# A change to a kernel

A Trainium2 kernel in Tile for eight cores. Each change is traced through the code before it is run; then its result is given, and at the end why.

## The kernel

This version passes the check below. Parts that the changes do not touch are left out, as marked.

~~~python
import itertools
import concourse.bass as bass
from concourse import mybir
from concourse.libnrt import ArmIdentity, get_dma_mask_from_physical
from concourse.masks import make_identity
BF = mybir.dt.bfloat16
F32 = mybir.dt.float32
U32 = mybir.dt.uint32
ACT = mybir.ActivationFunctionType
OP = mybir.AluOpType
AX = mybir.AxisListType
ds = bass.ds
C = 96
NB = 16
BW = 2048
NS = 8
SW = 4096
NRES = 0
GROUP = [list(range(8))]
PHYS = {ArmIdentity(k, n=128).logical: k for k in range(128)}
TAPS = [(4, 0, 0)] + [(3 * (a + 1) + (b + 1), a, b) for a in (-1, 0, 1) for b in (-1, 0, 1) if (a, b) != (0, 0)]
def input_shard_spec():
    return {"x": (("core_a", "core_b"), None, "hbm", None)}
def _ap(t):
    return t.ap() if hasattr(t, "ap") and callable(getattr(t, "ap")) else t
def kernel(tc, ins, outs):
    nc = tc.nc
    x, out = ins["x"], outs[0]
    pid = nc.partition_id()
    par = pid % 2
    npar = 1 - par
    base = (pid // 2) * 2
    wp_cm = tc.sbuf_pool(name="wp", bufs=1)
    wp = wp_cm.__enter__()
    xfp = [wp.tile([128, BW], BF, name=f"xf{i}") for i in range(NB)]
    xf = [t[:C, :] for t in xfp]
    xw_loc = [nc.dram_tensor(f"xw_loc{p}", [64, 6144], BF) for p in range(8)]
    xw_all = nc.dram_tensor("xw_all", [8, 8, 64, 6144], BF)
    ctxd = [nc.dram_tensor(f"ctxd{i}", [4, 32, 1536], BF) for i in range(NB)]
    ixd = [nc.dram_tensor(f"ixd{t}", [4, 3, 32], U32) for t in range(4)]
    wxd = [nc.dram_tensor(f"wxd{t}", [4, 3, 32], F32) for t in range(4)]
    bcd = [nc.dram_tensor(f"bcd{i}", [8, 512], BF) for i in range(NB)]
    ud = [nc.dram_tensor(f"ud{i}", [C, BW], BF) for i in range(NB)]
    ydd = [nc.dram_tensor(f"ydd{i}", [C, BW], BF) for i in range(NB - NRES)]
    oall = [nc.dram_tensor(f"oall{i}", [8, C, BW], BF) for i in range(NB)]
    sums = wp.tile([C, 2], F32, name="sums")
    ident = wp.tile([128, 128], BF, name="ident")
    Gm = wp.tile([C, C], F32, name="Gm")
    mhalf = wp.tile([C, 1], F32, name="mhalf")
    nc.gpsimd.memset(mhalf[:], -0.5)
    make_identity(nc, ident[:])
    def ld(name, ap, shape, eng=nc.sync):
        t = wp.tile(shape, BF, name=name)
        eng.dma_start(out=t[:], in_=ap)
        return t
    def col(name, key, eng=nc.sync):
        return ld(name, ins[key].rearrange("(c o) -> c o", o=1), [C, 1], eng)
    Wq, Wk, Wv, Wp = (ld(n, ins["L0_conv_" + n][:, :], [C, C], nc.scalar) for n in ("Wq", "Wk", "Wv", "Wp"))
# ... lines 59 to 62 left out
    tapw = wp.tile([C, 2, 9], BF, name="tapw")
# ... lines 64 to 69 left out
    xp6 = wp.tile([6, 2, C], BF, name="xp6")
    dtT = wp.tile([6, 2, C], BF, name="dtT")
    xpT = wp.tile([C, 2, 2], BF, name="xpT")
    dtb = wp.tile([C, 2], BF, name="dtb")
    alog = wp.tile([C, 2], BF, name="alog")
    dsk = wp.tile([C, 2], BF, name="dsk")
    for d, sel in ((0, par), (1, npar)):
        xpw = ins["L1_conv_x_proj_w"][ds(sel, 1), :, :]
        nc.sync.dma_start(out=xp6[:, d, :], in_=xpw[:, 0:6, :].rearrange("o r c -> (o r) c"))
        nc.sync.dma_start(out=xpT[:, d, :], in_=xpw[:, 6:8, :].rearrange("o r c -> c (o r)"))
        nc.sync.dma_start(out=dtT[:, d, :], in_=ins["L1_conv_dt_proj_w"][ds(sel, 1), :, :].rearrange("o c r -> (o r) c"))
        nc.sync.dma_start(out=dtb[:, d:d + 1], in_=ins["L1_conv_dt_proj_b"][ds(sel, 1), :].rearrange("o c -> c o"))
        nc.sync.dma_start(out=alog[:, d:d + 1], in_=ins["L1_conv_A_logs"][ds(sel * C, C), :])
        nc.sync.dma_start(out=dsk[:, d:d + 1], in_=ins["L1_conv_Ds"][ds(sel * C, C)].rearrange("(c o) -> c o", o=1))
    l0_cm = tc.sbuf_pool(name="l0", bufs=1)
    l0 = l0_cm.__enter__()
    wt = [l0.tile([C, 32, 64], BF, name=f"q{i}") for i in range(NB)]
    dg = [l0.tile([C, 32], BF, name=f"dg{i}") for i in range(NB)]
    idx = [l0.tile([C, 4], U32, name=f"ix{t}") for t in range(4)]
    wT = [l0.tile([C, 4], F32, name=f"wT{t}") for t in range(4)]
    sel3 = l0.tile([C, 32], BF, name="sel3")
    GT = [l0.tile([C, 6144], BF, name=f"G{k}") for k in range(2)]
    ev1 = wp.tile([C, 8, 2], F32, name="ev1")
    mxf = l0.tile([C, 512], BF, name="mxf")
    def gn_finish(tag, every, ps):
        tot = wp.tile([C, 2], F32, name=f"tot{tag}")
        nc.vector.tensor_tensor(tot[:], every[:, ds(base, 1), :].rearrange("c o f -> c (o f)"), every[:, ds(base + 1, 1), :].rearrange("c o f -> c (o f)"), OP.add)
        nc.tensor.matmul(ps, Gm[:], tot[:], start=True, stop=True)
        me = wp.tile([C, 2], F32, name=f"me{tag}")
        nc.vector.tensor_copy(me[:], ps)
        v = wp.tile([C, 1], F32, name=f"v{tag}")
        nc.vector.tensor_tensor(v[:], me[:, 0:1], me[:, 0:1], OP.mult)
        nc.vector.tensor_tensor(v[:], me[:, 1:2], v[:], OP.subtract)
        nc.vector.tensor_scalar(v[:], v[:], 0.0, 1e-5, OP.max, OP.add)
        rs = wp.tile([C, 1], F32, name=f"rs{tag}")
        nc.gpsimd.tensor_tensor(rs[:], v[:], mhalf[:], OP.pow)
        nb = wp.tile([C, 1], F32, name=f"nb{tag}")
        nc.vector.scalar_tensor_tensor(nb[:], me[:, 0:1], -1.0, rs[:], OP.mult, OP.mult)
        return rs, nb
    with tc.sbuf_pool(name="s2", bufs=1) as s2, tc.psum_pool(name="ps2", bufs=2) as ps2, tc.manual_schedule(
        engines={mybir.EngineType.PE, mybir.EngineType.Activation, mybir.EngineType.DVE}
    ):
        dall = s2.tile([C, 8, 2, 512], BF, name="dall")
        d32 = s2.tile([C, 512], F32, name="d32")
        dsl = s2.tile([C, 2, 512], BF, name="dsl")
        S = s2.tile([128, 4096], F32, name="S")
        def small(rows, cols):
            return ps2.tile([C, C], F32, name="w", bufs=1)[:rows, :cols]
        def tr(name, src):
            ps = small(C, C)
            nc.tensor.matmul(ps, src, ident[:C, :C], start=True, stop=True)
            t = wp.tile([C, C], BF, name=name)
            nc.vector.tensor_copy(t[:], ps)
            return t
        def mm(name, lhsT, rhs, shape, scale=1.0, dt=BF):
            ps = small(*shape)
            nc.tensor.matmul(ps, lhsT, rhs, start=True, stop=True)
            t = wp.tile(shape, dt, name=name)
            nc.vector.tensor_scalar(t[:], ps, scale, None, OP.mult)
            return t
        Pg = s2.tile([32, 32, 3], BF, name="Pg")
        nc.vector.tensor_copy(Pg[:], ident[:32, :32].rearrange("p (a o) -> p a o", o=1).to_broadcast([32, 32, 3]))
        pgv = Pg[:].rearrange("p a b -> p (a b)")
        psg = small(C, C)
        nc.tensor.matmul(psg, pgv, pgv, start=True, stop=True)
        nc.vector.tensor_scalar(Gm[:], psg, 1.0 / (3 * 65536.0), None, OP.mult)
        WqT, WkT, WvT = tr("WqT", Wq[:]), tr("WkT", Wk[:]), tr("WvT", Wv[:])
# ... lines 137 to 140 left out
        bsum = s2.tile([C, 1], BF, name="bsum")
# ... lines 142 to 144 left out
        lepf = s2.tile([C, 9], F32, name="lepf")
        nc.vector.tensor_copy(lepf[:], lepw[:])
        Lt = wp.tile([C, 9, C], BF, name="Lt")
        for t in range(9):
            nc.gpsimd.tensor_scalar(Lt[:, t, :], Wp[:], lepf[:, t:t + 1], None, OP.mult)
        AB = tuple(range(0, NB, 2)) + (13,)
        ND = NB - len(AB)
        bst = s2.tile([C, ND * 4, 6], F32, name="bst")
        acc = s2.tile([C, len(AB)], F32, name="acc")
        tot = ps2.tile([C, 512], F32, name="Q")
# ... lines 155 to 165 left out
        mv = s2.tile([C, 2], F32, name="mv")
        a2 = s2.tile([C, 2], F32, name="a2")
# ... lines 168 to 170 left out
        m2 = s2.tile([C, 1], F32, name="m2")
# ... lines 172 to 177 left out
        def maxpool(i):
            xv = xf[i].rearrange("c (r f) -> c r f", r=8)
            m1 = s2.tile([C, 4, 256], BF, name="m1", bufs=2)
            nc.vector.tensor_tensor(m1[:], xv[:, 0:4, :], xv[:, 4:8, :], OP.max)
            nc.vector.tensor_tensor(m1[:, 0:2, :], m1[:, 0:2, :], m1[:, 2:4, :], OP.max)
            nc.vector.tensor_tensor(m1[:, 0, :], m1[:, 0, :], m1[:, 1, :], OP.max)
            nc.vector.tensor_reduce(mxf[:, i * 32:(i + 1) * 32], m1[:, 0, :].rearrange("c (w k) -> c w k", k=8), AX.X, OP.max)
        NM = 2
# ... lines 186 to 188 left out
        def lepe(i, u):
            xu = wt[i][:, u * 8:(u + 1) * 8, :].rearrange("c w (r k) -> c r w k", r=8)
            L = ps2.tile([C, 8, 8, 8], F32, name="L", bufs=3)
            for n, (t, a, b) in enumerate(TAPS):
                ro, rn = max(0, -a), 8 - abs(a)
                ko, kn = max(0, -b), 8 - abs(b)
                nc.tensor.matmul(L[:, ro:ro + rn, :, ko:ko + kn], Lt[:, t, :], xu[:, ro + a:ro + a + rn, :, ko + b:ko + b + kn], start=n == 0, stop=n == 8)
            xs = xf[i].rearrange("c (r f) -> c r f", r=8)[:, :, u * 64:(u + 1) * 64]
            nc.vector.scalar_tensor_tensor(xs, L[:].rearrange("c r w k -> c r (w k)"), bout[:], xs, OP.add, OP.add)
            Q = ps2.tile([C, 512], F32, name="Q")
            nc.tensor.matmul(Q[:].rearrange("c (w k) -> c w k", k=64), Mqk[:], wt[i][:, u * 8:(u + 1) * 8, :], start=True, stop=True)
            nc.scalar.activation(wt[i][:, u * 8:(u + 1) * 8, :], Q[:].rearrange("c (w k) -> c w k", k=64), ACT.Identity, bias=bqk[:])
        def similar(t):
            for blk in range(8):
                pp, rh = blk // 2, blk % 2
                ps = ps2.tile([128, 512], F32, name="sps")
                for n, (a, b) in enumerate(((0, 0), (0, 1), (1, 0))):
                    nc.tensor.matmul(ps[:], dsl[:, a, t * 128:(t + 1) * 128], dall[:, :, b, pp * 128 + rh * 64:pp * 128 + rh * 64 + 64], start=n == 0, stop=n == 2)
                nc.scalar.activation(S[:, blk * 512:(blk + 1) * 512], ps[:], ACT.Copy)
        def top(t):
            v8 = s2.tile([128, 8], F32, name="v8", bufs=2)
            i8 = l0.tile([128, 8], U32, name=f"i8_{t}")
            nc.vector.max(v8[:], S[:])
            yield
            nc.vector.max_index(i8[:], v8[:], S[:])
            yield
            nm = s2.tile([128, 1], F32, name="nm", bufs=2)
            nc.vector.tensor_scalar(nm[:], v8[:, 0:1], -1.0, None, OP.mult)
            w3 = l0.tile([128, 3], F32, name=f"w3_{t}")
            nc.scalar.activation(w3[:], v8[:, 0:3], ACT.Exp, bias=nm[:])
            ws = s2.tile([128, 1], F32, name="ws", bufs=2)
            nc.vector.tensor_reduce(ws[:], w3[:], AX.X, OP.add)
            nc.vector.reciprocal(ws[:], ws[:])
            nc.vector.tensor_scalar(w3[:], w3[:], ws[:], None, OP.mult)
            for b in range(4):
                nc.sync.dma_start(out=ixd[t][b].rearrange("k w -> w k"), in_=i8[b * 32:b * 32 + 32, 0:3])
                nc.sync.dma_start(out=wxd[t][b].rearrange("k w -> w k"), in_=w3[b * 32:b * 32 + 32, :])
            nc.sync.dma_start(out=idx[t][:], in_=ixd[t][:, :, :].rearrange("b k w -> (k w) b"))
            nc.sync.dma_start(out=wT[t][:], in_=wxd[t][:, :, :].rearrange("b k w -> (k w) b"))
            yield
        def norm1(i):
            o = wt[i][:].rearrange("c w (r k) -> c r w k", r=8)
            v = xf[i].rearrange("c (r w k) -> c r w k", r=8, k=8)
            if i % 4 == 1 or i == 8:
                nc.scalar.activation(o, v, ACT.Identity, scale=rs1[:], bias=nb1[:])
            else:
                eng = nc.vector if i in (0, 2) else nc.gpsimd
                eng.tensor_scalar(o, v, rs1[:], nb1[:], OP.mult, OP.add)
            nc.sync.dma_start(out=xw_loc[i // 2][(i % 2) * 32:(i % 2) * 32 + 32, :].rearrange("n (c p) -> c n p", c=C), in_=wt[i][:])
        with tc.collective(replica_groups=GROUP, shared_outs=[dall[:], xw_all[:, :, :, :]], sems=9) as cc:
            for i in range(4):
                norm1(i)
            units = iter([(i, u) for i in range(4) for u in range(4)])
            def spread_piece(p):
                inc = cc.remote_dma_broadcast_einops(xw_all[p], xw_loc[p][:, :], remote_sem=cc.sems[1 + p], repeat="R n f -> S R n f")
                cc.wait_inc(cc.sems[1 + p], inc, acquire=[xw_all[p]])
# ... lines 245 to 259 left out
        taps = s2.tile([C, 9], F32, name="taps")
        nc.vector.tensor_copy(tapw[:, 1, :], tapw[:, 0, ::-1])
        nc.vector.tensor_copy(taps[:], tapw[:, ds(par, 1), :].rearrange("c o t -> c (o t)"))
        Ct = wp.tile([C, 9, C], BF, name="Ct")
        def conv_tap(t):
            tmp = s2.tile([C, C], BF, name="ctmp", bufs=2)
            nc.vector.tensor_scalar(tmp[:], Win[:, 0, :], taps[:, t:t + 1], None, OP.mult)
            ps = small(C, C)
            nc.tensor.matmul(ps, tmp[:], ident[:C, :C], start=True, stop=True)
            nc.vector.tensor_copy(Ct[:, t, :], ps)
# ... lines 270 to 272 left out
        WzT = tr("WzT", Win[:, 1, :])
        wos = s2.tile([C, C], BF, name="wos")
        nc.vector.tensor_scalar(wos[:], Wo[:], scw[:], None, OP.mult)
        WoT = tr("WoT", wos[:])
        Wd = [mm(f"Wd{d}", xp6[:, d, :], dtT[:, d, :], [C, C]) for d in range(2)]
        LBC = wp.tile([C, 4 * 8], BF, name="LBC")
# ... lines 279 to 281 left out
        XBC = wp.tile([C, 2, C], BF, name="XBC")
        for q in range(2):
            nc.vector.tensor_copy(XBC[:, q, :], xpT[:, 1, q:q + 1].to_broadcast([C, C]))
        C96 = wp.tile([C, C], BF, name="C96")
        nc.vector.tensor_scalar(C96[:], ident[:C, :C], 96.0, -1.0, OP.mult, OP.add)
        dsum = wp.tile([C, 1], F32, name="dsum")
        nc.vector.tensor_tensor(dsum[:], dsk[:, 0:1], dsk[:, 1:2], OP.add)
        Ev = wp.tile([C, 16], BF, name="Ev")
        nc.vector.memset(Ev[:], 0.0)
        nc.vector.memset(Ev[:, 0:16:5], 1.0)
        Eb = wp.tile([4, 4, C], BF, name="Eb")
        nc.vector.tensor_copy(Eb[:], ident[:4, :4].rearrange("p (a o) -> p a o", o=1).to_broadcast([4, 4, C]))
        negA = wp.tile([C, 2], F32, name="negA")
        nc.scalar.activation(negA[:], alog[:], ACT.Exp)
        nc.vector.tensor_scalar(negA[:], negA[:], -1.0, None, OP.mult)
        cbf = wp.tile([C, 1], F32, name="cbf")
        nc.vector.tensor_copy(cbf[:], cb[:])
        dtbf = wp.tile([C, 2], F32, name="dtbf")
        nc.vector.tensor_copy(dtbf[:], dtb[:])
        onwf = wp.tile([C, 2], F32, name="onwf")
        nc.vector.tensor_copy(onwf[:, 0:1], onw[:])
        nc.vector.tensor_copy(onwf[:, 1:2], onb[:])
        for k in range(3):
            nc.vector.tensor_copy(sel3[32 * k:32 * k + 32, :], ident[32 * k:32 * k + 32, 32 * k:32 * k + 32])
        for i in range(6, NB):
            steps = iter(())
            if i in (7, 9, 11, 13):
# ... lines 309 to 312 left out
                    lepe(i, u)
                if u != 1:
                    next(steps, None)
    acc2 = wp.tile([C, 2, NB], F32, name="acc2")
    table = xw_all[:, :, :, :].rearrange("a r n f -> (a r n) f")
    with tc.sbuf_pool(name="s4", bufs=2) as s4, tc.psum_pool(name="ps4", bufs=1) as ps4:
        CS, CT, ST, SG, AV = {}, {}, {}, {}, {}
        def gather(i):
            nc.gpsimd.indirect_dma_start(out=GT[i % 2][:C, :], out_offset=None, in_=table, in_offset=bass.IndirectOffsetOnAxis(ap=idx[i // 4][:, i % 4:i % 4 + 1], axis=0))
        def mix(t):
            for i in range(4 * t, 4 * t + 4):
                nc.gpsimd.tensor_scalar(dg[i][:], sel3[:], wT[t][:, i % 4:i % 4 + 1], None, OP.mult)
        def context(i, n):
            g = GT[i % 2]
            ps = ps4.tile([128, 512], F32, name="cp")
            for j in range(4):
                nc.tensor.matmul(ps[32 * j:32 * j + 32, :], dg[i][:], g[:, j * 1536 + n * 512:j * 1536 + n * 512 + 512], start=True, stop=True)
            def copy():
                if n == 0:
                    CS[i] = s4.tile([128, 1536], BF, name="cs")
                nc.scalar.activation(CS[i][:, n * 512:(n + 1) * 512], ps[:], ACT.Copy)
                if n == 2:
                    load_ctx(i)
            return copy
        def load_ctx(i):
            ctx = s4.tile([C, 32, 64], BF, name="ctx")
            cs = CS.pop(i)
            nc.sync.dma_start(out=ctxd[i][:, :, :].rearrange("j w f -> (j w) f"), in_=cs[:])
            for j in range(4):
                nc.sync.dma_start(out=ctx[24 * j:24 * j + 24, :, :], in_=ctxd[i][j].rearrange("w (c p) -> c w p", p=64))
            CT[i] = ctx
        def scores(u):
            i, w0 = u // 2, (u % 2) * 16
            ctx = CT[i]
            S = ps4.tile([128, 8, 64], F32, name="S", bufs=2)
            for w in range(16):
                g, wi, pa = w // 4, (w % 4) // 2, w % 2
                nc.tensor.matmul(S[wi * 64:wi * 64 + 64, 2 * g + pa, :], wt[i][:, w0 + w, :], ctx[:, w0 + w, :], start=True, stop=True)
            ST[u] = [S]
        def centre(u):
            S = ST[u][0]
            mx = s4.tile([128, 8], F32, name="mx")
            nc.vector.tensor_reduce(mx[:], S[:], AX.X, OP.max)
            E = s4.tile([128, 8, 64], F32, name="E", bufs=1)
            nc.vector.tensor_tensor(E[:], S[:], mx[:].rearrange("p (a o) -> p a o", o=1).to_broadcast([128, 8, 64]), OP.subtract)
            ST[u][0] = E
        def expo(u):
            Eb16 = s4.tile([128, 8, 64], BF, name="Eb16", bufs=3)
            nc.scalar.activation(Eb16[:], ST[u][0][:], ACT.Exp)
            ST[u][0] = Eb16
        def values(u):
            ctx, w0 = CT[u // 2], (u % 2) * 16
            V = ps4.tile([128, 2, 512], F32, name="V")
            for m in range(8):
                nc.tensor.matmul(V[:, m // 4, (m % 4) * C:(m % 4) * C + C], ctx[:, w0 + 2 * m:w0 + 2 * m + 2, :].rearrange("c a k -> c (a k)"), Wvp[:], start=True, stop=True)
            vsb = s4.tile([128, 8, C], BF, name="vsb", bufs=3)
            ST[u].append(vsb)
            return lambda: nc.scalar.activation(vsb[:].rearrange("p (a m) c -> p a (m c)", a=2), V[:, :, :4 * C], ACT.Copy)
        def weights(u):
            Eb16 = ST[u][0]
            sm = s4.tile([128, 8], F32, name="sm")
            nc.vector.tensor_reduce(sm[:], Eb16[:], AX.X, OP.add)
            nc.vector.reciprocal(sm[:], sm[:])
            nc.gpsimd.tensor_tensor(Eb16[:], Eb16[:], sm[:].rearrange("p (a o) -> p a o", o=1).to_broadcast([128, 8, 64]), OP.mult)
        def transp(u):
            at = ST[u][0]
            aT = ps4.tile([128, 4, 128], BF, name="aT")
            for g in range(4):
                nc.tensor.transpose(aT[:, g, :], at[:, 2 * g:2 * g + 2, :].rearrange("p a k -> p (a k)"), ident[:])
            aTs = s4.tile([128, 4, 128], BF, name="aTs")
            nc.vector.tensor_copy(aTs[:], aT[:])
            ST[u].append(aTs)
        def apply(u):
            i, h2 = u // 2, u % 2
            _, vsb, aTs = ST.pop(u)
            if h2 == 0:
                SG[i] = s4.tile([C, 2, BW], BF, name="sg")
            avs = []
            for pa in range(2):
                av = ps4.tile([C, 8, 64], F32, name=f"av{pa}")
                for m in range(8):
                    nc.tensor.matmul(av[:, m, :], vsb[pa * 64:pa * 64 + 64, m, :], aTs[pa * 64:pa * 64 + 64, m // 2, (m % 2) * 64:(m % 2) * 64 + 64], start=True, stop=True)
                avs.append(av)
            AV[u] = avs
        def residual(u):
            i, h2 = u // 2, u % 2
            for pa, av in enumerate(AV.pop(u)):
                xv, sv = (z.rearrange("c (r m two k) -> c two m r k", r=8, two=2, k=8)[:, pa, h2 * 8:h2 * 8 + 8] for z in (xf[i], SG[i][:, 0, :]))
                nc.vector.tensor_tensor(sv, xv, av[:].rearrange("c m (r k) -> c m r k", r=8), OP.add)
            if h2 == 1:
                nc.gpsimd.tensor_copy(SG[i][:, 1, :], SG[i][:, 0, ::-1])
        def finish(i, part):
            if part == 0:
                nc.scalar.activation(xf[i], SG[i][:, ds(par, 1), :].rearrange("c o f -> c (o f)"), ACT.Identity, accum_out=acc2[:, 0, i:i + 1])
            else:
                nc.scalar.activation(SG[i][:, 1, :], SG[i][:, 0, :], ACT.Square, accum_out=acc2[:, 1, i:i + 1])
        NU = 2 * NB
        with tc.manual_schedule(engines={mybir.EngineType.PE, mybir.EngineType.Activation, mybir.EngineType.DVE, mybir.EngineType.Pool}):
            mix(0)
            for i in range(2):
                gather(i)
            for i in range(2):
                for n in range(3):
                    context(i, n)()
            scores(0)
            vc0 = values(0)
            for i in range(2):
                gate = s4.tile([1, 1], BF, name="gate")
                nc.gpsimd.tensor_copy(gate[:], CT[i][0:1, 0, 0:1])
                gather(i + 2)
            for t in range(1, 4):
                mix(t)
            late = None
            for k in range(-1, NU + 6):
                i, h = k // 2, k % 2
                more = 0 <= k < NU and i + 2 < NB
                if late:
                    late()
                    late = None
                if 0 <= k - 3 < NU:
                    residual(k - 3)
                j = (k - 5) // 2
                if 0 <= j < NB:
                    finish(j, (k - 5) % 2)
                ca = context(i + 2, 2 * h) if more else None
                if 0 < k + 1 < NU:
                    scores(k + 1)
                if 0 <= k < NU:
                    centre(k)
                if 0 <= k - 1 < NU:
                    transp(k - 1)
                if 0 <= k - 2 < NU:
                    apply(k - 2)
                vc = vc0 if k < 0 else values(k + 1) if k + 1 < NU else None
                if 0 <= k < NU:
                    expo(k)
                if ca:
                    ca()
                if vc:
                    vc()
                if more and h == 0:
                    late = context(i + 2, 1)
                if 0 <= k < NU:
                    weights(k)
                    if h == 0:
                        nc.gpsimd.memset(xfp[i][C:, :], 0.0)
                    if more and h and i + 4 < NB:
                        gather(i + 4)
    l0_cm.__exit__(None, None, None)
    sums2 = wp.tile([C, 2], F32, name="sums2")
    nc.vector.tensor_reduce(sums2[:], acc2[:], AX.X, OP.add)
    ev2 = wp.tile([C, 8, 2], F32, name="ev2")
    l1_cm = tc.sbuf_pool(name="l1", bufs=1)
    l1 = l1_cm.__enter__()
    hal = l1.tile([C, 8, 256], BF, name="hal")
    with tc.collective(replica_groups=GROUP, shared_outs=[ev2[:], hal[:]], sems=2) as cc:
        inc = cc.remote_dma_broadcast_einops(ev2[:], sums2[:], remote_sem=cc.sems[0], repeat="R p f -> S p R f")
        inc2 = cc.remote_dma_broadcast_einops(hal[:], xf[NB - 1][:, 7 * 256:], remote_sem=cc.sems[1], repeat="R p f -> S p R f")
        cc.wait_inc(cc.sems[0], inc, acquire=[ev2[:]])
        cc.wait_inc(cc.sems[1], inc2, acquire=[hal[:]])
    with tc.psum_pool(name="pg2", bufs=1) as pg:
        rs2, nb2 = gn_finish("2", ev2, pg.tile([C, 2], F32, name="gnp")[:])
    hrow = l1.tile([C, 256], BF, name="hrow")
    nc.vector.tensor_copy(hrow[:], hal[:, ds(base + npar, 1), ::-1].rearrange("c o f -> c (o f)"))
    def norm2(o, i):
        nc.vector.tensor_scalar(o, i, rs2[:], nb2[:], OP.mult, OP.add)
    def padded(name, w, m, rows=C):
        t = l1.tile([128, m], BF, name=name)
        nc.gpsimd.memset(t[:], 0.0)
        nc.gpsimd.tensor_copy(t[:rows, :], w)
        return t
    pWz = padded("pWz", WzT[:], C)
    pWd = padded("pWd", Wd[1][:], C)
    pB, pC = (padded(f"pX{q}", XBC[:, q, :], C) for q in range(2))
    p96 = padded("p96", C96[:], C)
    pWo = padded("pWo", WoT[:], C)
    pEv = padded("pEv", Ev[:], 16)
    pEb = padded("pEb", Eb[:].rearrange("p a c -> p (a c)"), 4 * C, 4)
    yd = [l1.tile([128, BW], BF, name=f"yd{i}") for i in range(NRES)]
    for t in yd:
        nc.gpsimd.memset(t[C:, :], 0.0)
    hfin = wp.tile([C, 1], F32, name="hfin")
    def ring(name, n, cols, rows=C, engs=(nc.vector, nc.gpsimd), pool=None):
        ts = [pool.tile([128, cols], BF, name=f"{name}{k}", bufs=1) for k in range(n)]
        for k, t in enumerate(ts):
            engs[k % len(engs)].memset(t[rows:, :] if rows == C else t[:], 0.0)
        return itertools.cycle(ts)
    ru, rx = ring("u", 3, BW, engs=(nc.gpsimd,), pool=l1), ring("xz", 2, BW, engs=(nc.gpsimd,), pool=l1)
    with tc.sbuf_pool(name="a1", bufs=2) as a1, tc.psum_pool(name="pa1", bufs=2) as pa1:
        xnt = [a1.tile([C, 10, 258], BF, name=f"xnt{k}", bufs=1) for k in range(3)]
        for k in range(3):
            nc.gpsimd.memset(xnt[k][:], 0.0)
        us, xns, dl, e1 = {}, {}, {}, {}
        hp = [None]
        def norm(i):
            xn = xnt[i % 3]
            xns[i] = xn
            with tc.high_priority():
                norm2(xn[:, 1:9, 1:257], xf[i].rearrange("c (r f) -> c r f", r=8))
                if i > 0:
                    norm2(xn[:, 0, 1:257], xf[i - 1][:, 7 * 256:])
                norm2(xn[:, 9, 1:257], xf[i + 1][:, 0:256] if i < NB - 1 else hrow[:])
            us[i] = a1.tile([C, BW], BF, name="u", bufs=4)
        def conv(i, b, between=(), after=0):
            xn = xns[i]
            U = pa1.tile([C, 1024], F32, name="U", bufs=3)
            between = list(between)
            for hf in range(2):
                r0 = 4 * b + 2 * hf
                for n, (t, a, bb) in enumerate(TAPS):
                    nc.tensor.matmul(U[:, hf * 512:hf * 512 + 512].rearrange("c (r f) -> c r f", r=2), Ct[:, t, :], xn[:, r0 + 1 + a:r0 + 3 + a, 1 + bb:257 + bb], start=n == 0, stop=n == 8)
                    if between and 9 * hf + n >= after:
                        between.pop(0)()
            return lambda: nc.scalar.activation(us[i][:, b * 1024:(b + 1) * 1024], U[:], ACT.Silu, bias=cbf[:])
        def rows(i):
            u = us[i]
            bcp = pa1.tile([8, 512], F32, name="D")
            for j in range(4):
                nc.tensor.matmul(bcp[:], LBC[:, j * 8:(j + 1) * 8], u[:, j * 512:(j + 1) * 512], start=j == 0, stop=j == 3)
            bcs = a1.tile([8, 512], BF, name="bcs")
            nc.scalar.activation(bcs[:], bcp[:], ACT.Copy)
            nc.sync.dma_start(out=bcd[i][:, :], in_=bcs[:])
            nc.sync.dma_start(out=ud[i][:, :], in_=u[:])
        def delta(i, b, hf):
            u = us[i]
            if hf == 0:
                dl[i, b] = a1.tile([C, 1024], BF, name="dl", bufs=5)
            t = dl[i, b]
            o = b * 1024 + hf * 512
            D = pa1.tile([C, 512], F32, name="D")
            nc.tensor.matmul(D[:], Wd[0][:], u[:, o:o + 512], start=True, stop=True)
            nc.scalar.activation(t[:, hf * 512:hf * 512 + 512], D[:], ACT.Softplus, bias=dtbf[:, 0:1])
            if hf == 1:
                e = a1.tile([C, 1024], BF, name="e0", bufs=4)
                nc.gpsimd.tensor_tensor(e[:], t[:], u[:, b * 1024:(b + 1) * 1024], OP.mult)
                e1[i, b] = e
        def scan0(i, b):
            sl = slice(b * 1024, (b + 1) * 1024)
            bt = []
            for q in range(2):
                t = a1.tile([C, 1024], BF, name=f"bc{q}", bufs=3)
                nc.sync.dma_start(out=t[:], in_=bcd[i][q * 4 + 2 * b:q * 4 + 2 * b + 2, :].rearrange("(o j) n -> o (j n)", o=1).to_broadcast([C, 1024]))
                bt.append(t)
            dA = a1.tile([C, 1024], F32, name="dA", bufs=4)
            nc.scalar.activation(dA[:], dl[i, b][:], ACT.Exp, scale=negA[:, 0:1])
            e0 = e1[i, b]
            nc.vector.tensor_tensor(e0[:], e0[:], bt[0][:], OP.mult)
            h = a1.tile([C, 1024], BF, name="h")
            nc.vector.tensor_tensor_scan(h[:], dA[:], e0[:], 0.0 if hp[0] is None else hp[0][:, 1023:1024], OP.mult, OP.add)
            hp[0] = h
            if i < NRES:
                y, ysl = yd[i][:C, :], sl
            else:
                y, ysl = a1.tile([C, 1024], BF, name="ysp"), slice(0, 1024)
            t0 = bt[1]
            nc.vector.tensor_tensor(t0[:], h[:], bt[1][:], OP.mult)
            nc.vector.scalar_tensor_tensor(y[:, ysl], us[i][:, sl], dsum[:], t0[:], OP.mult, OP.add)
            if i >= NRES:
                nc.sync.dma_start(out=ydd[i - NRES][:, sl], in_=y[:, ysl])
        with tc.manual_schedule(engines={mybir.EngineType.PE, mybir.EngineType.Activation}):
            norm(0)
            norm(1)
            def second(chunks):
                P = [(i, b) for i in chunks for b in range(2)]
                return P, [(lambda i=i, b=b, hf=hf: delta(i, b, hf)) for i, b in P for hf in range(2)]
# ... lines 578 to 606 left out
            for i, b in P:
                scan0(i, b)
        nc.vector.tensor_copy(hfin[:], hp[0][:, 1023:1024])
    hev = wp.tile([C, 8, 1], F32, name="hev")
    with tc.collective(replica_groups=GROUP, shared_outs=[hev[:]], sems=1) as cc:
        inc = cc.remote_dma_broadcast_einops(hev[:], hfin[:], remote_sem=cc.sems[0], repeat="R p f -> S p R f")
        cc.wait_inc(cc.sems[0], inc, acquire=[hev[:]])
    hin0 = wp.tile([C, 1], F32, name="hin0")
    nc.vector.tensor_copy(hin0[:], hev[:, ds(base + npar, 1), :].rearrange("c o f -> c (o f)"))
    with tc.sbuf_pool(name="b1", bufs=2) as b1, tc.psum_pool(name="pb1", bufs=2) as pb1, tc.collective(
        replica_groups=GROUP, shared_outs=[o[:, :, :] for o in oall], sems=NB
    ) as cc:
        ryl, rh, ryc, rsq, rrr = ring("yl", 2, BW, pool=b1), ring("h", 4, 1024, pool=b1), ring("yc", 2, BW, pool=b1), ring("sq", 5, 512, pool=b1), ring("rr", 2, 512, 4, pool=b1)
        eps4 = b1.tile([4, 1], F32, name="eps4", bufs=1)
        nc.vector.memset(eps4[:], 1e-5)
        L, Z, DL, T1, YC, RR, OO = {}, {}, {}, {}, {}, {}, {}
        hb = [hin0, 0]
        VS, YD = {}, {}
        def load(i):
            u = next(ru)
            nc.sync.dma_start(out=u[:C, :], in_=ud[i][:, :])
            xn = next(rx)
            norm2(xn[:C, :], xf[i])
            L[i] = (u, None, xn)
        def loady(i):
            if i < NRES:
                y = yd[i]
            else:
                y = next(ryl)
                nc.sync.dma_start(out=y[:C, :], in_=ydd[i - NRES][:, :])
            YD[i] = y
        def gate(i):
            xn = L[i][2]
            Z[i] = b1.tile([C, BW], BF, name="sz", bufs=3)
            for j in range(4):
                sl = slice(j * 512, (j + 1) * 512)
                p = pb1.tile([C, 512], F32, name="zd", bufs=3)
                nc.tensor.matmul(p[:], pWz[:], xn[:, sl], start=True, stop=True)
                nc.scalar.activation(Z[i][:, sl], p[:], ACT.Silu)
        def delta1(i):
            u = L[i][0]
            def block(b, hf):
                if hf == 0:
                    DL[i, b] = (l1.tile([C, 1024], BF, name="dl1", bufs=3), l1.tile([C, 1024], BF, name="e1", bufs=4))
                d, e = DL[i, b]
                o = b * 1024 + hf * 512
                p = pb1.tile([C, 512], F32, name="zd", bufs=3)
                nc.tensor.matmul(p[:], pWd[:], u[:, o:o + 512], start=True, stop=True)
                nc.scalar.activation(d[:, hf * 512:hf * 512 + 512], p[:], ACT.Softplus, bias=dtbf[:, 1:2])
                if hf == 1:
                    nc.gpsimd.tensor_tensor(e[:], d[:], u[:C, b * 1024:(b + 1) * 1024], OP.mult)
            return [lambda b=b, hf=hf: block(b, hf) for b in (1, 0) for hf in range(2)]
        def decay(i):
            nc.scalar.preload_act_table_set("natural_log_exp_and_others")
            for b in (1, 0):
                dA = b1.tile([C, 1024], F32, name="dA", bufs=4)
                nc.scalar.activation(dA[:], DL[i, b][0][:], ACT.Exp, scale=negA[:, 1:2])
                DL[i, b] += (dA,)
        def spread(q, i, j):
            p = pb1.tile([C, 512], F32, name="bc")
            nc.tensor.matmul(p[:], (pB, pC)[q][:], L[i][0][:, j * 512:(j + 1) * 512], start=True, stop=True)
            return p
        def spread2(i, b):
            return [spread(0, i, 2 * b + hf) for hf in range(2)]
        def scan(i, b, ps):
            _, e, dA = DL.pop((i, b))
            for hf in range(2):
                nc.vector.tensor_tensor(e[:, hf * 512:hf * 512 + 512], e[:, hf * 512:hf * 512 + 512], ps[hf][:], OP.mult)
            h = next(rh)
            nc.vector.tensor_tensor_scan(h[:C, ::-1], dA[:, ::-1], e[:, ::-1], hb[0][:, 0:1], OP.mult, OP.add)
            hn = b1.tile([C, 1], F32, name="hn")
            nc.vector.tensor_copy(hn[:], h[:C, 0:1])
            hb[0] = hn
            T1[i, b] = h
        def spread_c(i, b):
            return [spread(1, i, 2 * b + hf) for hf in range(2)]
        def readout(i, b, ps):
            h = T1[i, b]
            for hf in range(2):
                nc.vector.tensor_tensor(h[:C, hf * 512:hf * 512 + 512], h[:C, hf * 512:hf * 512 + 512], ps[hf][:], OP.mult)
        def center(i):
# ... lines 688 to 690 left out
            var = pb1.tile([4, 512], F32, name="var", bufs=1)
            sqs = []
            def vsum(j):
                nc.tensor.matmul(var[:], pEv[:, j * 4:j * 4 + 4], sqs[j][:], start=j == 0, stop=j == 3)
            for j in range(4):
                b, hf = j // 2, j % 2
                sl = slice(j * 512, (j + 1) * 512)
                Y = pb1.tile([C, 512], F32, name="zd", bufs=3)
# ... lines 699 to 705 left out
        def rstd(i, vsum, var):
            for j in range(4):
                vsum(j)
            vs = b1.tile([4, 512], F32, name="vs", bufs=1)
            nc.scalar.activation(vs[:], var[:], ACT.Ln, scale=1.0 / C, bias=eps4[:])
            rr = next(rrr)
            nc.scalar.activation(rr[:4, :], vs[:], ACT.Exp, scale=-0.5)
            RR[i] = rr
        def project(i):
            yc, z = YC[i], Z[i]
            oo = b1.tile([C, 2, BW], BF, name="oo", bufs=2)
            OO[i] = oo
            def scale(j):
                sl = slice(j * 512, (j + 1) * 512)
                R = pb1.tile([C, 512], F32, name="bc")
                nc.tensor.matmul(R[:], pEb[:, j * C:(j + 1) * C], RR[i][:], start=True, stop=True)
                nc.vector.tensor_tensor(yc[:C, sl], yc[:C, sl], R[:], OP.mult)
                if j == 3:
                    nc.vector.tensor_scalar(yc[:C, :], yc[:C, :], onwf[:, 0:1], onwf[:, 1:2], OP.mult, OP.add)
                    nc.vector.tensor_tensor(yc[:C, :], yc[:C, :], z[:], OP.mult)
            def out_block(j):
                sl = slice(j * 512, (j + 1) * 512)
                O = pb1.tile([C, 512], F32, name="O")
                nc.tensor.matmul(O[:], ident[:, :C], xfp[i][:, sl], start=True, stop=False)
                nc.tensor.matmul(O[:], pWo[:], yc[:, sl], start=False, stop=True)
                nc.scalar.activation(oo[:, 0, sl], O[:], ACT.Copy)
# ... lines 732 to 747 left out
        def store(i):
            for arm in tc.SwitchCoreId([mybir.EngineType.SP], n=128):
                if arm.logical % 8 == 0:
                    for R_ in range(1, 8):
                        b_, hf = R_ // 2, R_ % 2
                        r0 = 8 * i if hf == 0 else 128 + 8 * (NB - 1 - i)
                        nc.sync.dma_start(out=out[b_, :, r0:r0 + 8, :].rearrange("c h w -> c (h w)"), in_=oall[i][R_])
        with tc.manual_schedule(engines={mybir.EngineType.PE, mybir.EngineType.Activation, mybir.EngineType.DVE}):
# ... lines 756 to 761 left out
            PR = {}
# ... lines 763 to 809 left out
~~~

## The check

Each version is built for the chip and then run in the instruction-level simulator with its race detector on. The run must end, and the outputs must be finite and agree with the reference within bounds. A version can fail by a data race, a semaphore race, a deadlock, NaN or inf, wrong values, a read of memory that it has not written, or a refusal by the build. The simulator fills memory that was never written with NaN and refuses most reads of bytes that still belong to an earlier tile. Tile gives a tile its slot at its first write; tiles of one tag take their slots in the order in which the code first writes them, while other ready work may be reordered; a deadlock over slots is found when the kernel is built. The race detector takes semaphore waits and drains, with what follows from them, as order. Queue order serves between TensorE's matmuls and transposes, except in the row-tile case below; on another engine it does not order a compute instruction's write after an earlier compute instruction's read, whatever the distance. It also counts as data races, when nothing orders them, two engines on one PSUM bank and 32-partition quadrant, reads included; two matmuls from different row tiles of one tiling mode into one bank and quadrant; and two Pool instructions in which different Q7 cores both read or both write the same 16 partitions, the cores being counted from each operand's start partition. A wait on an engine's compute instruction covers its earlier compute instructions. Most reads of SBUF or PSUM bytes last written under another tensor's name are refused, padding included.

## Change 1, to the kernel above

~~~diff
--- before.py
+++ after.py
@@ -37,8 +37,7 @@
     xw_loc = [nc.dram_tensor(f"xw_loc{p}", [64, 6144], BF) for p in range(8)]
     xw_all = nc.dram_tensor("xw_all", [8, 8, 64, 6144], BF)
     ctxd = [nc.dram_tensor(f"ctxd{i}", [4, 32, 1536], BF) for i in range(NB)]
-    ixd = [nc.dram_tensor(f"ixd{t}", [4, 3, 32], U32) for t in range(4)]
-    wxd = [nc.dram_tensor(f"wxd{t}", [4, 3, 32], F32) for t in range(4)]
+    pkd = [nc.dram_tensor(f"pkd{t}", [128, 6], U32) for t in range(4)]
     bcd = [nc.dram_tensor(f"bcd{i}", [8, 512], BF) for i in range(NB)]
     ud = [nc.dram_tensor(f"ud{i}", [C, BW], BF) for i in range(NB)]
     ydd = [nc.dram_tensor(f"ydd{i}", [C, BW], BF) for i in range(NB - NRES)]
@@ -85,12 +84,13 @@
     l0 = l0_cm.__enter__()
     wt = [l0.tile([C, 32, 64], BF, name=f"q{i}") for i in range(NB)]
     dg = [l0.tile([C, 32], BF, name=f"dg{i}") for i in range(NB)]
-    idx = [l0.tile([C, 4], U32, name=f"ix{t}") for t in range(4)]
-    wT = [l0.tile([C, 4], F32, name=f"wT{t}") for t in range(4)]
+    pk = [l0.tile([C, 4, 2], U32, name=f"pk{t}") for t in range(4)]
+    def load_pk(t):
+        for k in range(3):
+            nc.sync.dma_start(out=pk[t][32 * k:32 * k + 32, :, :], in_=pkd[t][:, 2 * k:2 * k + 2].rearrange("(b w) f -> w b f", b=4))
     sel3 = l0.tile([C, 32], BF, name="sel3")
     GT = [l0.tile([C, 6144], BF, name=f"G{k}") for k in range(2)]
     ev1 = wp.tile([C, 8, 2], F32, name="ev1")
-    mxf = l0.tile([C, 512], BF, name="mxf")
     def gn_finish(tag, every, ps):
         tot = wp.tile([C, 2], F32, name=f"tot{tag}")
         nc.vector.tensor_tensor(tot[:], every[:, ds(base, 1), :].rearrange("c o f -> c (o f)"), every[:, ds(base + 1, 1), :].rearrange("c o f -> c (o f)"), OP.add)
@@ -113,6 +113,7 @@
         d32 = s2.tile([C, 512], F32, name="d32")
         dsl = s2.tile([C, 2, 512], BF, name="dsl")
         S = s2.tile([128, 4096], F32, name="S")
+        mxf = s2.tile([C, 512], BF, name="mxf")
         def small(rows, cols):
             return ps2.tile([C, C], F32, name="w", bufs=1)[:rows, :cols]
         def tr(name, src):
@@ -207,24 +208,24 @@
                 nc.scalar.activation(S[:, blk * 512:(blk + 1) * 512], ps[:], ACT.Copy)
         def top(t):
             v8 = s2.tile([128, 8], F32, name="v8", bufs=2)
-            i8 = l0.tile([128, 8], U32, name=f"i8_{t}")
+            i8 = s2.tile([128, 8], U32, name="i8", bufs=2)
+            pki = l0.tile([128, 6], U32, name=f"pki{t}")
             nc.vector.max(v8[:], S[:])
             yield
             nc.vector.max_index(i8[:], v8[:], S[:])
             yield
             nm = s2.tile([128, 1], F32, name="nm", bufs=2)
             nc.vector.tensor_scalar(nm[:], v8[:, 0:1], -1.0, None, OP.mult)
-            w3 = l0.tile([128, 3], F32, name=f"w3_{t}")
+            w3 = s2.tile([128, 3], F32, name="w3", bufs=2)
             nc.scalar.activation(w3[:], v8[:, 0:3], ACT.Exp, bias=nm[:])
             ws = s2.tile([128, 1], F32, name="ws", bufs=2)
             nc.vector.tensor_reduce(ws[:], w3[:], AX.X, OP.add)
             nc.vector.reciprocal(ws[:], ws[:])
-            nc.vector.tensor_scalar(w3[:], w3[:], ws[:], None, OP.mult)
-            for b in range(4):
-                nc.sync.dma_start(out=ixd[t][b].rearrange("k w -> w k"), in_=i8[b * 32:b * 32 + 32, 0:3])
-                nc.sync.dma_start(out=wxd[t][b].rearrange("k w -> w k"), in_=w3[b * 32:b * 32 + 32, :])
-            nc.sync.dma_start(out=idx[t][:], in_=ixd[t][:, :, :].rearrange("b k w -> (k w) b"))
-            nc.sync.dma_start(out=wT[t][:], in_=wxd[t][:, :, :].rearrange("b k w -> (k w) b"))
+            nc.vector.tensor_scalar(pki[:, 1:6:2].bitcast(F32), w3[:], ws[:], None, OP.mult)
+            nc.vector.tensor_copy(pki[:, 0:6:2], i8[:, 0:3])
+            nc.sync.dma_start(out=pkd[t][:, :], in_=pki[:])
+            if t == 0:
+                load_pk(t)
             yield
         def norm1(i):
             o = wt[i][:].rearrange("c w (r k) -> c r w k", r=8)
@@ -313,15 +314,15 @@
                     lepe(i, u)
                 if u != 1:
                     next(steps, None)
-    acc2 = wp.tile([C, 2, NB], F32, name="acc2")
+    acc2 = wp.tile([C, 6 * NB], F32, name="acc2")
     table = xw_all[:, :, :, :].rearrange("a r n f -> (a r n) f")
     with tc.sbuf_pool(name="s4", bufs=2) as s4, tc.psum_pool(name="ps4", bufs=1) as ps4:
         CS, CT, ST, SG, AV = {}, {}, {}, {}, {}
         def gather(i):
-            nc.gpsimd.indirect_dma_start(out=GT[i % 2][:C, :], out_offset=None, in_=table, in_offset=bass.IndirectOffsetOnAxis(ap=idx[i // 4][:, i % 4:i % 4 + 1], axis=0))
+            nc.gpsimd.indirect_dma_start(out=GT[i % 2][:C, :], out_offset=None, in_=table, in_offset=bass.IndirectOffsetOnAxis(ap=pk[i // 4][:, i % 4, 0:1], axis=0))
         def mix(t):
             for i in range(4 * t, 4 * t + 4):
-                nc.gpsimd.tensor_scalar(dg[i][:], sel3[:], wT[t][:, i % 4:i % 4 + 1], None, OP.mult)
+                nc.gpsimd.tensor_scalar(dg[i][:], sel3[:], pk[t][:, i % 4, 1:2].bitcast(F32), None, OP.mult)
         def context(i, n):
             g = GT[i % 2]
             ps = ps4.tile([128, 512], F32, name="cp")
@@ -380,7 +381,7 @@
             for g in range(4):
                 nc.tensor.transpose(aT[:, g, :], at[:, 2 * g:2 * g + 2, :].rearrange("p a k -> p (a k)"), ident[:])
             aTs = s4.tile([128, 4, 128], BF, name="aTs")
-            nc.vector.tensor_copy(aTs[:], aT[:])
+            nc.scalar.activation(aTs[:], aT[:], ACT.Copy)
             ST[u].append(aTs)
         def apply(u):
             i, h2 = u // 2, u % 2
@@ -388,26 +389,31 @@
             if h2 == 0:
                 SG[i] = s4.tile([C, 2, BW], BF, name="sg")
             avs = []
-            for pa in range(2):
-                av = ps4.tile([C, 8, 64], F32, name=f"av{pa}")
-                for m in range(8):
-                    nc.tensor.matmul(av[:, m, :], vsb[pa * 64:pa * 64 + 64, m, :], aTs[pa * 64:pa * 64 + 64, m // 2, (m % 2) * 64:(m % 2) * 64 + 64], start=True, stop=True)
+            for q in range(2):
+                av = ps4.tile([C, 8, 8, 8], F32, name=f"av{q}")
+                for w in range(8):
+                    m, pa = 4 * q + w // 2, w % 2
+                    nc.tensor.matmul(av[:, :, w, :], vsb[pa * 64:pa * 64 + 64, m, :], aTs[pa * 64:pa * 64 + 64, m // 2, (m % 2) * 64:(m % 2) * 64 + 64], start=True, stop=True)
                 avs.append(av)
             AV[u] = avs
         def residual(u):
             i, h2 = u // 2, u % 2
-            for pa, av in enumerate(AV.pop(u)):
-                xv, sv = (z.rearrange("c (r m two k) -> c two m r k", r=8, two=2, k=8)[:, pa, h2 * 8:h2 * 8 + 8] for z in (xf[i], SG[i][:, 0, :]))
-                nc.vector.tensor_tensor(sv, xv, av[:].rearrange("c m (r k) -> c m r k", r=8), OP.add)
-            if h2 == 1:
-                nc.gpsimd.tensor_copy(SG[i][:, 1, :], SG[i][:, 0, ::-1])
-        def finish(i, part):
-            if part == 0:
-                nc.scalar.activation(xf[i], SG[i][:, ds(par, 1), :].rearrange("c o f -> c (o f)"), ACT.Identity, accum_out=acc2[:, 0, i:i + 1])
+            for q, av in enumerate(AV.pop(u)):
+                xv, sv = (z.rearrange("c (r f) -> c r f", r=8)[:, :, h2 * 128 + q * 64:h2 * 128 + q * 64 + 64] for z in (xf[i], SG[i][:, 0, :]))
+                nc.vector.scalar_tensor_tensor(sv, av[:].rearrange("c r w k -> c r (w k)"), 1.0, xv, OP.mult, OP.add, accum_out=acc2[:, 2 * u + q:2 * u + q + 1])
+        junk = s4.tile([C, 1024], BF, name="junk", bufs=1)
+        def square(i, q):
+            nc.scalar.activation(junk[:], SG[i][:, 0, q * 1024:(q + 1) * 1024], ACT.Square, accum_out=acc2[:, 4 * NB + 2 * i + q:4 * NB + 2 * i + q + 1])
+        def reverse(i):
+            nc.gpsimd.tensor_copy(SG[i][:, 1, :], SG[i][:, 0, ::-1])
+        def restore(i):
+            src = SG[i][:, ds(par, 1), :].rearrange("c o f -> c (o f)")
+            if i == NB - 1:
+                nc.scalar.activation(xf[i], src, ACT.Copy)
             else:
-                nc.scalar.activation(SG[i][:, 1, :], SG[i][:, 0, :], ACT.Square, accum_out=acc2[:, 1, i:i + 1])
+                nc.gpsimd.tensor_copy(xf[i], src)
         NU = 2 * NB
-        with tc.manual_schedule(engines={mybir.EngineType.PE, mybir.EngineType.Activation, mybir.EngineType.DVE, mybir.EngineType.Pool}):
+        with tc.manual_schedule(engines={mybir.EngineType.PE, mybir.EngineType.Activation, mybir.EngineType.DVE, mybir.EngineType.Pool, mybir.EngineType.SP}):
             mix(0)
             for i in range(2):
                 gather(i)
@@ -421,6 +427,8 @@
                 nc.gpsimd.tensor_copy(gate[:], CT[i][0:1, 0, 0:1])
                 gather(i + 2)
             for t in range(1, 4):
+                load_pk(t)
+            for t in range(1, 4):
                 mix(t)
             late = None
             for k in range(-1, NU + 6):
@@ -429,38 +437,46 @@
                 if late:
                     late()
                     late = None
+                if 0 < k + 1 < NU:
+                    scores(k + 1)
+                ca = context(i + 2, 2 * h) if more else None
+                if 0 <= k - 1 < NU:
+                    transp(k - 1)
+                if 0 <= k < NU:
+                    centre(k)
+                    expo(k)
                 if 0 <= k - 3 < NU:
                     residual(k - 3)
-                j = (k - 5) // 2
-                if 0 <= j < NB:
-                    finish(j, (k - 5) % 2)
-                ca = context(i + 2, 2 * h) if more else None
-                if 0 < k + 1 < NU:
-                    scores(k + 1)
-                if 0 <= k < NU:
-                    centre(k)
-                if 0 <= k - 1 < NU:
-                    transp(k - 1)
-                if 0 <= k - 2 < NU:
-                    apply(k - 2)
                 vc = vc0 if k < 0 else values(k + 1) if k + 1 < NU else None
-                if 0 <= k < NU:
-                    expo(k)
                 if ca:
                     ca()
                 if vc:
                     vc()
+                j = (k - 4) // 2
+                if 0 <= j < NB:
+                    square(j, k % 2)
+                    if j == NB - 1 and k % 2 == 0:
+                        square(j, 1)
                 if more and h == 0:
                     late = context(i + 2, 1)
+                if 0 <= k - 2 < NU:
+                    apply(k - 2)
                 if 0 <= k < NU:
                     weights(k)
-                    if h == 0:
-                        nc.gpsimd.memset(xfp[i][C:, :], 0.0)
                     if more and h and i + 4 < NB:
                         gather(i + 4)
+                if 0 <= j < NB:
+                    if k % 2 == 0:
+                        reverse(j)
+                        if j == NB - 1:
+                            restore(j)
+                            break
+                    else:
+                        restore(j)
     l0_cm.__exit__(None, None, None)
     sums2 = wp.tile([C, 2], F32, name="sums2")
-    nc.vector.tensor_reduce(sums2[:], acc2[:], AX.X, OP.add)
+    nc.vector.tensor_reduce(sums2[:, 0:1], acc2[:, :4 * NB], AX.X, OP.add)
+    nc.vector.tensor_reduce(sums2[:, 1:2], acc2[:, 4 * NB:], AX.X, OP.add)
     ev2 = wp.tile([C, 8, 2], F32, name="ev2")
     l1_cm = tc.sbuf_pool(name="l1", bufs=1)
     l1 = l1_cm.__enter__()
@@ -481,13 +497,6 @@
         nc.gpsimd.memset(t[:], 0.0)
         nc.gpsimd.tensor_copy(t[:rows, :], w)
         return t
-    pWz = padded("pWz", WzT[:], C)
-    pWd = padded("pWd", Wd[1][:], C)
-    pB, pC = (padded(f"pX{q}", XBC[:, q, :], C) for q in range(2))
-    p96 = padded("p96", C96[:], C)
-    pWo = padded("pWo", WoT[:], C)
-    pEv = padded("pEv", Ev[:], 16)
-    pEb = padded("pEb", Eb[:].rearrange("p a c -> p (a c)"), 4 * C, 4)
     yd = [l1.tile([128, BW], BF, name=f"yd{i}") for i in range(NRES)]
     for t in yd:
         nc.gpsimd.memset(t[C:, :], 0.0)
@@ -497,21 +506,21 @@
         for k, t in enumerate(ts):
             engs[k % len(engs)].memset(t[rows:, :] if rows == C else t[:], 0.0)
         return itertools.cycle(ts)
-    ru, rx = ring("u", 3, BW, engs=(nc.gpsimd,), pool=l1), ring("xz", 2, BW, engs=(nc.gpsimd,), pool=l1)
     with tc.sbuf_pool(name="a1", bufs=2) as a1, tc.psum_pool(name="pa1", bufs=2) as pa1:
         xnt = [a1.tile([C, 10, 258], BF, name=f"xnt{k}", bufs=1) for k in range(3)]
         for k in range(3):
-            nc.gpsimd.memset(xnt[k][:], 0.0)
+            nc.gpsimd.memset(xnt[k][:, :, 0:258:257], 0.0)
+        nc.gpsimd.memset(xnt[0][:, 0, :], 0.0)
         us, xns, dl, e1 = {}, {}, {}, {}
         hp = [None]
         def norm(i):
             xn = xnt[i % 3]
             xns[i] = xn
             with tc.high_priority():
-                norm2(xn[:, 1:9, 1:257], xf[i].rearrange("c (r f) -> c r f", r=8))
                 if i > 0:
                     norm2(xn[:, 0, 1:257], xf[i - 1][:, 7 * 256:])
                 norm2(xn[:, 9, 1:257], xf[i + 1][:, 0:256] if i < NB - 1 else hrow[:])
+                norm2(xn[:, 1:9, 1:257], xf[i].rearrange("c (r f) -> c r f", r=8))
             us[i] = a1.tile([C, BW], BF, name="u", bufs=4)
         def conv(i, b, between=(), after=0):
             xn = xns[i]
@@ -607,6 +616,16 @@
             for i, b in P:
                 scan0(i, b)
         nc.vector.tensor_copy(hfin[:], hp[0][:, 1023:1024])
+        pWz = padded("pWz", WzT[:], C)
+        pWd = padded("pWd", Wd[1][:], C)
+        pB, pC = (padded(f"pX{q}", XBC[:, q, :], C) for q in range(2))
+        p96 = padded("p96", C96[:], C)
+        pWo = padded("pWo", WoT[:], C)
+        pEv = padded("pEv", Ev[:], 16)
+        pEb = padded("pEb", Eb[:].rearrange("p a c -> p (a c)"), 4 * C, 4)
+        ru, rx = ring("u", 3, BW, engs=(nc.gpsimd,), pool=l1), ring("xz", 2, BW, engs=(nc.gpsimd,), pool=l1)
+        for t in reversed(xfp):
+            nc.gpsimd.memset(t[C:, :], 0.0)
     hev = wp.tile([C, 8, 1], F32, name="hev")
     with tc.collective(replica_groups=GROUP, shared_outs=[hev[:]], sems=1) as cc:
         inc = cc.remote_dma_broadcast_einops(hev[:], hfin[:], remote_sem=cc.sems[0], repeat="R p f -> S p R f")
~~~

### Trace

1. The diff, hunk by hunk.
- DRAM: `ixd`, `wxd` become `pkd[t]` [128,6] U32.
- `idx`, `wT` become `pk[t]` [C,4,2] U32, filled by `load_pk`. `mxf` moves to pool s2.
- `top`: `i8`, `w3` become s2 tags of two buffers. New `pki` [128,6] has indices in even columns and weights in odd ones.
- `acc2` becomes [C,96]. `gather` and `mix` read `pk`.
- `transp` evacuates on ScalarE.
- `apply`: PSUM tiles `av{q}` replace `av{pa}`. `residual` gets `accum_out`. `finish` becomes `square` and `restore`, and the reversal in `residual` becomes `reverse`.
- The manual schedule adds SP. The k loop is reordered. `sums2` is made by two reduces.
- The pads, rings and `xfp[C:]` memsets move after the scans. `xnt` memsets shrink. `norm` reorders its writes.

2. Does `pk` hold the right index? `top` puts query p = 32b + w on partition p, with column 2k the index and 2k+1 the weight. `load_pk` sends `pkd[t][:, 2 * k:2 * k + 2].rearrange("(b w) f -> w b f", b=4)` to partitions 32k..32k+31, so `pk[32k+w, b]` = (index, weight). The old `(k w) b` layout was the same. All six `pki` columns are written: `pki[:, 1:6:2]` and `pki[:, 0:6:2]`. Table rows number 8·8·64 = 4096, so a VectorE copy of the integers stays exact.

3. Are later `pk` tiles written before use? `load_pk(0)` runs inside `top(0)`. Gathers 0..3 use `pk[0]`. `load_pk(1..3)` precedes `mix(1..3)`, and `gather(4)` comes at k=1, inside the loop. SP is now in code order: context loads 0 and 1, then the `pk` loads. Each of those depends only on earlier work, so no cycle arises there.

4. `acc2` columns. `residual(u)` writes 2u+q, for u=0..31 giving 0..63. `square` writes 64+2i+q, giving 64..95. The reduces take `:64` and `64:`. Every column is written: at k=34, j=15 the loop runs `square(15, 0)` (k%2 = 0) and `square(15, 1)`, then reverse, restore and break. For j=0, k=4 and k=5 give q=0 and q=1.

5. Does any square precede its data? `SG[j]` is complete after `residual(2j+1)`, issued at k=2j+4 above `square(j, 0)`. `restore(j)` comes at k=2j+5, after `reverse(j)` at 2j+4. `SG[i]` first writes at k=2i+3, and `SG[i-2]` was last read at k=2i+1. Two `sg` slots suffice.

6. Slot order for `vsb`, three buffers. In iteration k, `vc()` first writes vsb(k+1), whose slot was vsb(k-2); that is still to be read by `apply(k - 2)`, now placed later in the code. Is this a cycle? ScalarE's `vc` waits for PE's apply(k-2). PE before that apply holds `scores(k+1)`, `context`, `transp(k-1)`, `values(k+1)` and the late `context(i + 2, 1)`. The last needs `cp` freed by `ca()`, which is before `vc()` on ScalarE. apply(k-2) itself needs aTs(k-2), copied in iteration k-1, and `av` slots freed by residual(k-3), on VectorE before weights(k). None of these needs `vc(k+1)`, so the wait is satisfied.

7. Other slots. `E` has one buffer: centre(k) waits expo(k-1), already earlier on ScalarE. `Eb16` has three: expo(k) reuses Eb16(k-3), last read by transp(k-3) in iteration k-2. `V`: values(k+1) follows vc(k). `aT`: transp(k-1) on PE follows the copy of iteration k-1. All close.

8. `apply`, geometry. q selects windows 8q..8q+7, with `m, pa = 4 * q + w // 2, w % 2`, so window 2m+pa = 8q+w. Output `av[:, :, w, :]` is [96,8,8], rhs [64,64]: equal element counts, and `similar` already pairs a 2-D out with a 3-D rhs. `residual` takes columns h2·128+q·64.., matching (w k). Values are right as arithmetic. `scalar_tensor_tensor` has one PSUM input and one SBUF input, legal for VectorE.

9. `apply`, PE array. Which row tile does each matmul use? Operands are `vsb[pa * 64:pa * 64 + 64, m, :]` and `aTs[pa * 64:pa * 64 + 64, ...]`: K=64, start partition 0 for pa=0 and 64 for pa=1. The Trainium skill's TensorE page takes the row position from where the operands start in SBUF, so these are two row tiles of one mode. Before, `av{pa}` gave each pa its own PSUM tile, hence its own bank. Now for q=0: w=0 uses rows 0-63, w=1 rows 64-127, w=2 rows 0-63, and so on, all into `av0`. That tile is [96, 512] F32 = 2048 bytes, exactly one bank, on quadrants 0-2.

10. Could something order w=0 and w=1? They name disjoint columns of `av0` and follow back to back on PE; nothing between them waits on the other. Tile leaves two TensorE instructions to queue order only, which is not enough across row tiles. The skill's PSUM page says different row tiles cannot access one bank at the same time and that software must synchronise them; it measured error 1004 or silently wrong sums. The check names precisely this pair as a data race. First reached at k=2, `apply(0)`, and repeated for every u. No schedule avoids it, since PE order is manual.

11. Remaining places. `xnt`: columns 0 and 257 of all rows plus row 0 of `xnt[0]` are zeroed. `norm(0)` writes rows 1-8 and 9, cols 1..256, and row 0 came from the memset. `norm(1)`, `norm(2)` write row 0 themselves, and `norm(3)` overwrites row 0 of `xnt[0]`. Covered.

12. The `xfp[C:]` memsets precede `out_block`, the printed reader of `xfp[i][:, sl]` over 128 partitions. `pWz` and the rings precede the b1 phase. `mxf` in s2 outlives `maxpool`; its reader lies in lines left out. `restore` on Pool touches only SBUF.

13. Weighing. Slots, indices and coverage close. One fault stands, certain on every schedule: alternating row tiles writing one PSUM bank and quadrant in `apply`. No refusal by the build is seen ahead of it. The forecast is that the race detector will report two matmuls on `av0` at the first `apply`.

Verdict before the run: it fails with a data race (chance of passing: 4 in 100).

### Result

The version failed with a data race.

~~~text
concourse.bass_interp.WorkerRaceCondition: Worker process crashed during simulation: 2 (exit code 1), 3 (exit code 1), 4 (exit code 1), 5 (exit code 1), 6 (exit code 1), 8 (exit code 1)
Worker 2 raised bass_rust.PsumBankConflict: PSUM bank conflict (core 1): PE WRITE(av0_2050) and the earlier PE WRITE(av0_2050) both use PSUM bank 6, partitions 0-31, and nothing orders them: the earlier instruction is PE instruction #1885 and engine PE is only synchronized with PE instructions through #1859. PSUM collision: two Tensor Engine matmuls from different row tiles (stationary operands at SBUF partitions 0 and 64, tiling mode 64x128) write the same PSUM bank quadrant (partitions 0-95 and 0-95) without ordering. The PE array runs different row tiles of one tiling mode concurrently; on  [cut]
Prior Instruction I-2051 :  PE Matmult out=[dt.float32@av0_2050_set:[[512, 96], [64, 8], [1, 8]]] in=[dt.bfloat16@aTs_1963_set:[[512, 64], [1, 64]], dt.bfloat16@vsb_1852_set:[[768, 64], [1, 96]]] start_tensor_calc=True stop_tensor_calc=True tile_size=(64, 128) tile_position=(0, 0) ldweights=False  layer=timed_kernel
Current Instruction I-2052 :  PE Matmult out=[dt.float32@av0_2050_set+8:[[512, 96], [64, 8], [1, 8]]] in=[dt.bfloat16@aTs_1963_set+32768:[[512, 64], [1, 64]], dt.bfloat16@vsb_1852_set+49152:[[768, 64], [1, 96]]] start_tensor_calc=True stop_tensor_calc=True tile_size=(64, 128) tile_position=(64, 0) ldweights=False  layer=timed_kernel
Prior Instruction Traceback:
File "kernel.py", line 463, in kernel
apply(k - 2)
File "kernel.py", line 396, in apply
nc.tensor.matmul(av[:, :, w, :], vsb[pa * 64:pa * 64 + 64, m, :], aTs[pa * 64:pa * 64 + 64, m // 2, (m % 2) * 64:(m % 2) * 64 + 64], start=True, stop=True)
~~~

## Trying a fix

Steps 9 and 10 found it: the message's `av0_2050`, written at tile positions (0, 0) and (64, 0) by I-2051 and I-2052, is the pa=0, pa=1 pair in `apply`. The message is cut. All PSUM banks are used, so one row tile must serve both parities.

~~~diff
--- before.py
+++ after.py
@@ -376,4 +376,5 @@
             nc.vector.reciprocal(sm[:], sm[:])
             nc.gpsimd.tensor_tensor(Eb16[:], Eb16[:], sm[:].rearrange("p (a o) -> p a o", o=1).to_broadcast([128, 8, 64]), OP.mult)
+        aTz = [s4.tile([128, 4, 2, 128], BF, name=f"aTz{k}", bufs=1) for k in range(2)]
         def transp(u):
             at = ST[u][0]
@@ -381,6 +382,7 @@
             for g in range(4):
                 nc.tensor.transpose(aT[:, g, :], at[:, 2 * g:2 * g + 2, :].rearrange("p a k -> p (a k)"), ident[:])
-            aTs = s4.tile([128, 4, 128], BF, name="aTs")
-            nc.scalar.activation(aTs[:], aT[:], ACT.Copy)
+            aTs = aTz[u % 2]
+            for pa in range(2):
+                nc.scalar.activation(aTs[pa * 64:pa * 64 + 64, :, pa, :], aT[pa * 64:pa * 64 + 64, :, :], ACT.Copy)
             ST[u].append(aTs)
         def apply(u):
@@ -394,5 +396,5 @@
                 for w in range(8):
                     m, pa = 4 * q + w // 2, w % 2
-                    nc.tensor.matmul(av[:, :, w, :], vsb[pa * 64:pa * 64 + 64, m, :], aTs[pa * 64:pa * 64 + 64, m // 2, (m % 2) * 64:(m % 2) * 64 + 64], start=True, stop=True)
+                    nc.tensor.matmul(av[:, :, w, :], vsb[:, m, :], aTs[:, m // 2, pa, (m % 2) * 64:(m % 2) * 64 + 64], start=True, stop=True)
                 avs.append(av)
             AV[u] = avs
@@ -402,7 +404,6 @@
                 xv, sv = (z.rearrange("c (r f) -> c r f", r=8)[:, :, h2 * 128 + q * 64:h2 * 128 + q * 64 + 64] for z in (xf[i], SG[i][:, 0, :]))
                 nc.vector.scalar_tensor_tensor(sv, av[:].rearrange("c r w k -> c r (w k)"), 1.0, xv, OP.mult, OP.add, accum_out=acc2[:, 2 * u + q:2 * u + q + 1])
-        junk = s4.tile([C, 1024], BF, name="junk", bufs=1)
         def square(i, q):
-            nc.scalar.activation(junk[:], SG[i][:, 0, q * 1024:(q + 1) * 1024], ACT.Square, accum_out=acc2[:, 4 * NB + 2 * i + q:4 * NB + 2 * i + q + 1])
+            nc.scalar.activation(xf[i][:, q * 1024:(q + 1) * 1024], SG[i][:, 0, q * 1024:(q + 1) * 1024], ACT.Square, accum_out=acc2[:, 4 * NB + 2 * i + q:4 * NB + 2 * i + q + 1])
         def reverse(i):
             nc.gpsimd.tensor_copy(SG[i][:, 1, :], SG[i][:, 0, ::-1])
@@ -431,4 +432,6 @@
             for t in range(1, 4):
                 mix(t)
+            for t in aTz:
+                nc.gpsimd.memset(t[:], 0.0)
             late = None
             for k in range(-1, NU + 6):
~~~

Every `apply` matmul now spans 128 rows; the zeroed half of `aTz` cancels the other parity, so `av0` and `av1` see one row tile. Two `aTz` tiles take 2048 bytes more than the two `aTs` slots, exactly what dropping `junk` frees. `square` may overwrite `xf[i]`, whose last reader precedes it and which `restore` rewrites whole. The ScalarE order still closes. The risk is a second fault in the later phases, which the first run never reached. Chance of passing: 72 in 100.

The patched version was refused by the build.

~~~text
(TensorCopy: I-4443)Source Kernel "test_kernel:timed_kernel"File "kernel.py",line 495 [INTERNAL_ERROR] [NCC_IBIR243] Access pattern out of bounds. Pattern: [[2048,96],[-1,256]] - Please open a support ticket at https:/issues/new. You may also be able to obtain more information using the 'XLA_IR_DEBUG' and 'XLA_HLO_DEBUG' environment variables.
~~~

### A second try, on top of the first

The run reports no conflict on `av0` now; a refusal that the race had hidden shows. Counted from the diff, line 495 is the copy into `hrow`. Its source `hal` has rows of 8 x 256 = 2048 elements, and `[-1,256]` is `::-1` over 256 of them. The start, (base + npar) * 256 + 255, depends on the core and is likely held in a register. Counted from 0 instead, the pattern runs down to -255, outside the tensor. Neither change 1 nor the first patch touches this line, and the message does not show what set the refusal off; likely it is how the moved allocations place `hal`. This repair keeps the core-dependent start and the negative step in separate instructions. This is the only printed line that joins them.

~~~diff
--- before.py
+++ after.py
@@ -493,5 +493,8 @@
         rs2, nb2 = gn_finish("2", ev2, pg.tile([C, 2], F32, name="gnp")[:])
     hrow = l1.tile([C, 256], BF, name="hrow")
-    nc.vector.tensor_copy(hrow[:], hal[:, ds(base + npar, 1), ::-1].rearrange("c o f -> c (o f)"))
+    with tc.sbuf_pool(name="hr", bufs=1) as hr:
+        hfw = hr.tile([C, 256], BF, name="hfw")
+        nc.vector.tensor_copy(hfw[:], hal[:, ds(base + npar, 1), :].rearrange("c o f -> c (o f)"))
+        nc.vector.tensor_copy(hrow[:], hfw[:, ::-1])
     def norm2(o, i):
         nc.vector.tensor_scalar(o, i, rs2[:], nb2[:], OP.mult, OP.add)
~~~

The copy into `hfw` steps forward from the core-dependent start, as the reads of `ev2` do, and the reversal starts at the fixed element 255, as that of `tapw` starts at a fixed element. The values in `hrow` stay the same. `hfw` takes 512 bytes in a pool closed before `a1` opens, so the later totals do not grow. The risk is that the refusal has another root, or that a further one stands behind it. Chance of passing: 66 in 100.

The patched version passed the check.

The pass shows that neither the reported race nor the refusal is left; it was not run on a chip. The patch cures the race. "A refusal that the race had hidden" is not shown: the version with change 1 had reached the simulator. The first patched version was refused by the build, so the missing report on `av0` showed nothing yet; only the last run does. Nor was it so that "one row tile must serve both parities": the kernel before the change kept the parities apart in `av0` and `av1`, which took the same two banks. Nor does the pass prove the guess about how `hal` is placed. Given up: half of each contraction multiplies zeros, one ScalarE copy per unit becomes two, and `restore(i)` must wait for both squares of `xf[i]`. No other place to mend shows.

## Why change 1 failed

The deciding rule goes by bank and quadrant, not by columns: matmuls from different row tiles of one tiling mode may not write one bank and quadrant unordered, and PE queue order does not serve there. The check and the Trainium skill's PSUM page both say so. Before the change `av{pa}` gave each row tile its own bank. On a chip the run would fail too: the page measured such writes as error 1004 at four or more fp32 columns per matmul, and each here writes 64.

The second fault is a refusal of the copy into `hrow`, which joined a core-dependent start and a negative step. The message says only that the pattern is out of bounds; that the build left the core-dependent part of the start, or all of it, out of its bound is an inference. The split form, a forward copy and then a reversal from a fixed start, passes. Why the unchanged line was accepted in the kernel above the change, and refused after the first patch, no run shows.

The trace in hindsight. The forecast of the verdict was right, and steps 9 and 10 decided it: row tiles from start partitions 0 and 64, one 2048-byte bank, no wait between neighbours. `acc2`'s columns (64 + 32 = 96) and the last trip (k=34, j=15) recount correctly. Steps 3 and 6, on SP order and the `vsb` slots, concern an order of calls that the patches leave alone, and the patched version passes, so those doubts are settled for the check. Step 12 left the reader of `mxf` to lines not printed; the pass settles that too. Step 13 saw no refusal by the build ahead of the race. None was reported ahead of it, but one at the copy into `hrow` followed the first patch, and no step looked at that line.

To carry over. When a change regroups matmuls over PSUM tiles, list for each bank the SBUF start partitions of the operands: two K=64 matmuls of one tiling mode starting at partitions 0 and 64 must not write one bank and quadrant unordered, even at disjoint columns. When a reversed slice also has a core-dependent start, the build may refuse it; a forward copy followed by a reversal from a fixed start passed here.
